# A change to a kernel

A Trainium2 kernel in raw Bass. Each change is traced through the code before it is run; then its result is given, and at the end why.

## The inputs

The reference program's inputs, by name, type and shape:

~~~text
x: float32 [6250, 128]
src: int32 [100000]
dst: int32 [100000]
edge_attr_32: float32 [100000, 32]
edge_weight: float32 [100000]
L0_gnn_W1: float32 [128, 128]
L0_gnn_b1: float32 [128]
L0_gnn_W2: float32 [128, 1]
L0_gnn_b2: float32 [1]
L0_gnn_W4: float32 [128, 128]
L0_gnn_b4: float32 [128]
L1_gnn_W0: float32 [128, 128]
L1_gnn_b0: float32 [128]
L1_gnn_W1: float32 [128, 128]
L1_gnn_b1: float32 [128]
L1_gnn_attention: float32 [2, 4, 32]
L1_gnn_scale: float32 [2, 4, 32]
L1_gnn_offset: float32 [2, 4, 32]
L2_gnn_Wq: float32 [128, 128]
L2_gnn_bq: float32 [128]
L2_gnn_Wk: float32 [128, 128]
L2_gnn_bk: float32 [128]
L2_gnn_Wv: float32 [128, 128]
L2_gnn_bv: float32 [128]
L2_gnn_We: float32 [32, 8]
L2_gnn_be: float32 [8]
L2_gnn_Wo: float32 [128, 128]
L2_gnn_bo: float32 [128]
L2_gnn_ln1_g: float32 [128]
L2_gnn_ln1_b: float32 [128]
L2_gnn_W1: float32 [128, 512]
L2_gnn_b1: float32 [512]
L2_gnn_W2: float32 [512, 128]
L2_gnn_b2: float32 [128]
L2_gnn_ln2_g: float32 [128]
L2_gnn_ln2_b: float32 [128]
L3_gnn_W1: float32 [128, 128]
L3_gnn_a_src1: float32 [4, 32]
L3_gnn_a_dst1: float32 [4, 32]
L3_gnn_b1: float32 [128]
L3_gnn_W2: float32 [128, 128]
L3_gnn_a_src2: float32 [4, 32]
L3_gnn_a_dst2: float32 [4, 32]
L3_gnn_b2: float32 [128]
~~~

## The kernel

This version passes the check below. Parts that the changes do not touch are left out, as marked.

~~~python
import concourse.bass as bass
from concourse import mybir
from contextlib import ExitStack
F32 = mybir.dt.float32
I32 = mybir.dt.int32
BF16 = mybir.dt.bfloat16
ALU = mybir.AluOpType
ACT = mybir.ActivationFunctionType
AX = mybir.AxisListType
N = 6250
E = 100000
D = 128
P = 128
CH = 784
EP = P * CH
B = 14
NG = CH // B
IT = NG // 2
# ... lines 19 to 24 left out
BIG = 1e30
# ... lines 26 to 28 left out
ROW = 132
ITEM = 138
TURN = {0: 0, 2: 1, 3: 2, 4: 3}
HEADS = [1, 4, 8, 4, 4]
HD1 = [129, 33, 17, 33, 33]
FW = [h * d for h, d in zip(HEADS, HD1)]
GW = [256, 136, 264, 136, 136]
VO = [128, 0, 128, 0, 0]
SW = [129, 136, 144, 136, 136]
ZW = [ROW, ROW, ROW, 4, 4]
GMAX, SMAX = max(GW), max(SW)
# ... lines 40 to 44 left out
    def __init__(self, sem, start=0):
        self.sem, self.count = sem, start
    def add(self, by=1):
# ... lines 48 to 50 left out
def build(nc, a, out):
    with ExitStack() as ctx:
        def sb(name, shape, dt=F32):
            return ctx.enter_context(nc.sbuf_tensor(name, shape, dt))
        def sem(name):
            return ctx.enter_context(nc.semaphore(name))
# ... lines 57 to 60 left out
        spread_wide = dram("spread_wide", [EP, ROW])
# ... lines 62 to 69 left out
        by_src = dram("by_src", [EP, ITEM])
        rows = sb("rows", [P, 2 * B * GMAX])
        dstf = sb("dstf", [P, 2, B, ROW])
        sums = sb("sums", [P, 2 * B * SMAX])
# ... lines 74 to 87 left out
        ident = sb("ident", [P, P])
        ones = sb("ones", [P, P])
# ... lines 90 to 98 left out
        b2b = sb("b2b", [P, 1])
        b1c = sb("b1c", [P, 4])
        eps = sb("eps", [P, 2])
        attr = sb("attr", [P, 2, B * 32])
# ... lines 103 to 108 stand in the diff
        mx = sb("mx", [P, 8 * (B + 1)])
        df = sb("df", [P, 8 * (B + 1)])
        ex = sb("ex", [P, 8 * (B + 1)])
        wt = sb("wt", [P, 2, B])
# ... lines 113 to 116 left out
        fixr = sb("fixr", [P, SMAX])
        fixm = sb("fixm", [P, 4, 8])
        fixk = sb("fixk", [P, 16])
        zrow = sb("zrow", [P, ROW])
        chunkf = sb("chunkf", [P, 2])
        firstk = sb("firstk", [P, 1])
        stage = rows[:, 0:KB * GMAX]
        nrows = [sums[:, k * KB * SMAX:(k + 1) * KB * SMAX] for k in range(NS)]
        o = KB * GMAX
        xT = rows[:, o:o + KB * P]
        t1 = rows[:, o + KB * P:o + 2 * KB * P].rearrange("p (b d) -> p b d", d=P)
        t2 = rows[:, o + 2 * KB * P:o + 3 * KB * P].rearrange("p (b d) -> p b d", d=P)
        o += 3 * KB * P
        zsts = [rows[:, o + k * KB * ROW:o + (k + 1) * KB * ROW] for k in range(ZS)]
        slim_at = KB * 136
        x1s = [t2, rows[:, o:o + KB * P].rearrange("p (b d) -> p b d", d=P)]
        yq = rows[:, o + KB * P:o + 2 * KB * P].rearrange("p (b d) -> p b d", d=P)
        dflat = dstf[:, :, :, :].rearrange("p s b d -> p (s b d)")
        hT = dflat[:, 0:4 * KB * P].rearrange("p (c n) -> p c n", c=4)
# ... lines 136 to 150 left out
        numbers_at = 2 * B * ITEM
# ... lines 152 to 165 left out
        highi = dflat[:, 0:CH].bitcast(I32)
        highf = dflat[:, CH:2 * CH]
        lowf = dflat[:, 2 * CH:3 * CH]
        keyf = dflat[:, 3 * CH:4 * CH]
# ... lines 170 to 172 left out
        zeros = sums[:, 0:B * ROW]
        dhotL = [hot_turned(rows, s * ntile // 2, P) for s in range(2)]
        dhotH = [hot_turned(rows, ntile + s * (B * NB // 2), NB) for s in range(2)]
        o = ntile + B * NB
        dlowb = rows[:, o:o + CH // 2].bitcast(BF16)
        dhighb = rows[:, o + CH // 2:o + CH].bitcast(BF16)
        o += CH
        dcnt = rows[:, o:o + NB]
        dincl = rows[:, o + 64:o + 64 + NB]
        begf = rows[:, o + 128:o + 128 + NB]
        dends = rows[:, o + 192:o + 192 + NB]
# ... lines 184 to 190 stand in the diff
        hotH = [hot_turned(rows, 2 * ntile + s * (B * NB // 2), NB) for s in range(2)]
        o = 2 * ntile + B * NB
        picked = rows[:, o:o + B * NB].rearrange("p (b w) -> p b w", w=NB)
        o += B * NB
        lows = [msg[:, 0:ntile].rearrange("p (b c) -> p b c", c=P), rows[:, o:o + ntile].rearrange("p (b c) -> p b c", c=P)]
        hotT = [sums[:, s * ntile:(s + 1) * ntile].rearrange("p (b w) -> p b w", b=B) for s in range(2)]
# ... lines 197 to 204 stand in the diff
        psT = psA[:, 2048:3072]
        psX = psA[:, 3072:4096]
        msgp = psA[:, 0:B * max(FW)]
        gated = psA[:, 2 * D:(B + 2) * D]
        exq = psA[:, B * max(FW):B * max(FW) + 8 * (B + 1)]
        held = psA[:, 2048:2048 + B * D].rearrange("p (b d) -> p b d", d=D)
        heldS = psA[:, 0:B * ROW].rearrange("p (b d) -> p b d", d=ROW)
        seen_at = 2048
        seenf = psA[:, seen_at:seen_at + CH]
        seen = seenf.rearrange("p (w b) -> p w b", b=16)
        earlier = psA[:, seen_at + CH:seen_at + CH + P]
        nodep = psA[:, seen_at + CH + P:seen_at + CH + P + 1]
# ... lines 217 to 223 stand in the diff
        mmO = psMf[:, 0:KB * D].rearrange("p (b d) -> p b d", d=D)
        mmH = psMf[:, 1024:1024 + KB * D].rearrange("p (b d) -> p b d", d=D)
        mmA = psMf[:, 1024 + KB * D:1024 + KB * (D + 8)].rearrange("p (b d) -> p b d", d=8)
        loaded = sem("loaded")
# ... lines 228 to 235 left out
        dbase_sums = sem("dbase_sums")
        attr_ready = sem("attr_ready")
        sort_open = sem("sort_open")
        payload_ready = sem("payload_ready")
# ... lines 240 to 248 stand in the diff
        zero_tile = sem("zero_tile")
        pool_const = sem("pool_const")
        consts = sem("consts")
        ends_ready = sem("ends_ready")
# ... lines 253 to 279 left out
        acc_step = sem("acc_step")
# ... lines 281 to 286 left out
        diag1_ready = sem("diag1_ready")
        diag1_done = sem("diag1_done")
# ... lines 289 to 303 left out
        scores_ready = sem("scores_ready")
        weights_ready = sem("weights_ready")
        sums_ready = sem("sums_ready")
# ... lines 307 to 359 left out
        def _(sp):
# ... lines 361 to 364 left out
            def chunks(tile, name, done):
                flat = a[name]
                for lo, hi in SPLIT:
                    sp.dma_start(tile[lo:hi, 0:CH], flat[lo * CH:hi * CH].rearrange("(p c) -> p c", c=CH)).then_inc(done, 16)
# ... lines 369 to 379 left out
            sp.dma_start(spread_slim.rearrange("(p c) d -> p (c d)", c=CH), sums[:, 0:CH * 4]).then_inc(slim_zeroed, 16)
            sp.dma_start(attr_tail[LASTV:CH, :].rearrange("(p r) d -> p (r d)", p=32), sums[0:32, 0:(CH - LASTV) // 32 * 32]).then_inc(attr_ready, 16)
# ... lines 382 to 388 left out
            low_all = low_rows.rearrange("r c -> (r c)").rearrange("(o n) -> o n", o=1)
            by_chunk = by_src.rearrange("(p c) k -> p c k", c=CH)
            def low_digits(g):
                sp.wait_ge(built, g + 1)
# ... lines 393 to 403 stand in the diff
                at = bass.ds(g * (B * 32), B * 32)
                for lo, hi in SPLIT:
                    sp.dma_start(attr[lo:hi, s, :], a["edge_attr_32"][lo * CH:hi * CH, :].rearrange("(p c) d -> p (c d)", c=CH)[:, at]).then_inc(attr_landed[s], 16)
                sp.dma_start(attr[P - 1:P, s, :], attr_tail.rearrange("(p c) d -> p (c d)", p=1)[:, at]).then_inc(attr_landed[s], 16)
            for ph in range(6):
# ... lines 409 to 437 left out
                if ZW[ph] == 4:
                    sp.dma_start(dflat[:, 0:CH * 4], view.rearrange("p c d -> p (c d)")).then_inc(slim_in, 16)
                if ZW[ph] == ROW:
# ... lines 441 to 447 left out
                    sp.wait_ge(ends1_copied, 1)
                    sp.dma_start(ends_src.rearrange("(b p) o -> b (p o)", p=P), endT).then_inc(ends1_saved, 16)
                if ph == 1:
                    for s in range(2):
# ... lines 452 to 465 stand in the diff
            pool.memset(dsti, N).then_inc(zero_tile, 1)
            pool.wait_ge(zero_tile, 1)
            pool.memset(src[:, :], N).then_inc(zero_tile, 1)
# ... lines 469 to 473 left out
            pool.memset(ident[:, :], 0.0).then_inc(pool_const, 1)
            pool.memset(ones[:, :], 1.0).then_inc(pool_const, 1)
            pool.iota(coli, pattern=[[1, P]], base=0, channel_multiplier=0).then_inc(pool_const, 1)
            pool.iota(fixi[:, 0:2], pattern=[[0, 2]], base=CH, channel_multiplier=CH).then_inc(pool_const, 1)
            pool.memset(sums[:, :], 0.0).then_inc(zeros_ready, 1)
            pool.wait_ge(pool_const, 5)
            pool.affine_select(out=ident[:, :], in_=ident[:, :], compare_op=ALU.not_equal, fill=1.0, base=0,
                               pattern=[[-1, P]], channel_multiplier=1).then_inc(pool_const, 1)
            pool.affine_select(out=tmpm, in_=ones[:, :], compare_op=ALU.is_gt, fill=0.0, base=0,
                               pattern=[[1, P]], channel_multiplier=-1).then_inc(pool_const, 1)
            pool.affine_select(out=tmp2, in_=ones[:, :], compare_op=ALU.is_gt, fill=0.0, base=0,
# ... lines 485 to 509 left out
            for ph in range(6):
# ... lines 511 to 534 left out
                if ph == 1:
                    scatter_edges()
                    pool.wait_ge(firstsrc_ready, 1)
# ... lines 538 to 546 stand in the diff
                        for s in range(2):
                            g = it * 2 + s
                            pool.wait_ge(idx_staged, g + (1 + TURN[ph] * (NG + 2)))
                            pool.wait_ge(rows_used, g + (1 + TURN[ph] * NG))
                            for j in range(B):
                                at = (s * B + j) * GW[ph]
                                pool.indirect_dma_start(rows[:, at:at + GW[ph]], None, table[ph][:, :],
                                                        bass.IndirectOffsetOnAxis(ap=idx[:, s, j:j + 1], axis=0)).then_inc(rows_landed[s], 16)
                    for s in range(2):
                        pool.wait_ge(sums_saved[s], 16 + 16 * IT * (TURN[ph] + 1))
                    pool.wait_ge(fix1_ready, 1)
                k = 2 if ph == 1 else 1
                pool.indirect_dma_start(fixr[:, 0:SW[ph]], None, states[ph][:, :],
                                        bass.IndirectOffsetOnAxis(ap=fixi[:, k:k + 1], axis=0)).then_inc(fix_in, 16)
                pool.wait_ge(fix_ready, ph + 1)
                pool.indirect_dma_start(states[ph][:, :], bass.IndirectOffsetOnAxis(ap=fixi[:, k:k + 1], axis=0),
                                        fixr[:, 0:SW[ph]], None).then_inc(fix_out, 16)
                pool.wait_ge(fix_out, 16 * (ph + 1))
        @block.tensor
        def _(pe):
            def turn(blocks, src_of):
                for b in range(blocks):
                    last = pe.transpose(psT[:, b * P:(b + 1) * P], src_of(b), ident[:, :])
# ... lines 570 to 572 left out
            pe.matmul(dcells, ident[:, :], zrow[:, 0:NB], start=True, stop=True)
            pe.matmul(cells, ident[:, :], zrow[:, 0:NB], start=True, stop=True)
# ... lines 575 to 580 left out
            pe.matmul(dcells, ident[:, :], zrow[:, 0:NB], start=False, stop=True, skip_group_check=True).then_inc(dhist_done, 1)
            pe.wait_ge(dbase_asked, 1)
            pe.matmul(psX[:, 0:NB], tmpm, dcnt, start=True, stop=True)
            pe.matmul(psX[:, 64:64 + NB], ones[:, :], dcnt, start=True, stop=True).then_inc(dbase_sums, 1)
            pe.wait_ge(ends_ready, 1)
            pe.transpose(psX[0:NB, 128:128 + P], dends, ident[:, :]).then_inc(endsT_ready, 1)
            pe.wait_ge(loaded, 16 * LOADS)
            def first_digits():
                pe.wait_ge(diag_ready, 1)
                pe.matmul(psX[:, 0:P], ones[:, :], tA, start=True, stop=True)
                pe.matmul(psX[:, P:2 * P], ones[:, :], tB, start=True, stop=True).then_inc(diag_done, 1)
                pe.wait_ge(keys_ready, 1)
                for b in range(7):
                    m = pe.transpose(psT[0:LB, b * P:(b + 1) * P], lowf[:, b * LB:(b + 1) * LB], ident[:, :])
# ... lines 595 to 601 left out
            def source_bases():
                pe.wait_ge(base_asked, 1)
                pe.matmul(psX[:, 256:256 + NB], tmpm, cnt, start=True, stop=True)
                pe.matmul(psX[:, 320:320 + NB], ones[:, :], cnt, start=True, stop=True).then_inc(base_sums, 1)
                pe.wait_ge(ends1_ready, 1)
                pe.transpose(psT[0:NB, 0:P], endf, ident[:, :]).then_inc(ends1_T, 1)
# ... lines 608 to 612 left out
            def rank_edges():
                pe.wait_ge(built, 3)
                prefixes(0)
                for g in range(NG):
                    s = g % 2
                    pe.wait_ge(cell_ready, g + 1)
                    for lo, hi, at in RANKS:
                        for j in range(lo, hi):
                            t = psA[:, at + (j - lo) * NB:at + (j - lo + 1) * NB]
# ... lines 622 to 630 left out
            for ph in range(5):
# ... lines 632 to 689 left out
                if ph == 0:
                    first_digits()
                    count_sources()
# ... lines 693 to 700 stand in the diff
                            g = it * 2 + s
                            pe.wait_ge(attr_landed[s], it * 48 + 48)
                            pe.wait_ge(attr_copied, g + 1)
                            for q in range(4):
                                w = P if q < 3 else 64
                                m = pe.transpose(psT[0:w, q * P:(q + 1) * P], attr[:, s, q * P:q * P + w], ident[:, :])
# ... lines 707 to 709 left out
                            for q in range(4):
                                w = P if q < 3 else 64
                                m = pe.matmul(psX[:, q * 32:q * 32 + w // 4], attrT[0:w, q * P:(q + 1) * P], Web[0:w, 0:w // 4],
                                              start=True, stop=True)
                            m.then_inc(ebias_done, 1)
                H, F, d1 = HEADS[ph], FW[ph], HD1[ph]
                last = sums[:, (B + B - 1) * SW[ph]:2 * B * SW[ph]]
                pe.wait_ge(sums_ready, NG * (ph + 1))
                if ph == 0:
                    pe.matmul(psX[:, 0:F], chains[0][:, :], last[:, 0:F], start=True, stop=True).then_inc(st_carry, 1)
# ... lines 720 to 722 left out
                for k in range(H // 4):
                    m = pe.matmul(psM[:, k, :], ones[:, :], dflat[:, k * 512:(k + 1) * 512], start=True, stop=True)
                m.then_inc(st_max, 1)
                pe.wait_ge(st_exp, ph)
                for h in range(H):
                    m = pe.transpose(psM[:, 2 + h // 4, h % 4 * P:(h % 4 + 1) * P], dflat[:, 1024 + h * P:1024 + (h + 1) * P], ident[:, :])
                m.then_inc(st_turn, 1)
                pe.wait_ge(st_copy, ph)
                for h in range(H):
                    m = pe.matmul(psX[:, h * d1:(h + 1) * d1], dflat[:, 2048 + h * P:2048 + (h + 1) * P],
                                  last[:, h * d1:(h + 1) * d1], start=True, stop=True)
                m.then_inc(st_carry, 1)
        @block.scalar
        def _(act):
# ... lines 737 to 744 left out
            for k, name in enumerate(BIAS):
                load(bias[:, k, :], a[name].rearrange("(o d) -> o d", o=1).to_broadcast([P, D]))
            load(beb[:, :], a["L2_gnn_be"].rearrange("(o d) -> o d", o=1).to_broadcast([P, 8]))
            load(b2b[:, :], a["L0_gnn_b2"].rearrange("(o d) -> o d", o=1).to_broadcast([P, 1]))
# ... lines 749 to 765 left out
            act.activation(endT, psX[0:NB, 128:128 + P], ACT.Copy).then_inc(ends_copied, 1)
# ... lines 767 to 774 left out
            def payloads():
# ... lines 776 to 778 left out
                for g in range(NG):
# ... lines 780 to 783 left out
                    act.activation(payload[:, s, :, 0:ROW].rearrange("p b (h d) -> p b h d", d=33)[:, :, :, 0:32],
                                   heldS[:, :, 0:D].rearrange("p b (h d) -> p b h d", d=32), ACT.Copy)
                    act.activation(payload[:, s, :, ROW:ROW + 4], heldS[:, :, D:ROW], ACT.Copy).then_inc(held_copied, 1)
                    act.activation(payload[:, s, :, ITEM - 2], ew[:, ce], ACT.Copy)
                    act.activation(payload[:, s, :, ITEM - 1], src[:, ce], ACT.Copy).then_inc(payload_ready, 1)
            def sorted_pass():
                n = 4 * (B + 1)
                def exponentials(g):
# ... lines 792 to 806 stand in the diff
            for ph in range(6):
                def turned():
                    t.add()
# ... lines 810 to 868 left out
                H, d1, F, W = HEADS[ph], HD1[ph], FW[ph], SW[ph]
# ... lines 870 to 878 left out
                for it in range(IT if ph != 1 else 0):
                    for s in range(2):
                        g = it * 2 + s
                        act.wait_ge(scores_ready, g + (1 + ph * NG))
                        if ph == 0:
                            act.activation(ex[:, s * B:(s + 1) * B], ex[:, s * B:(s + 1) * B], ACT.Exp, scale=-1.0, bias=b2b[:, 0:1]).then_inc(gate_ready, 1)
                            act.wait_ge(weights_ready, g + 1)
                            for j in range(B):
                                at = (s * B + j) * GW[0] + D
                                m = act.activation(gated[:, j * D:(j + 1) * D], rows[:, at:at + D], ACT.Copy, scale=wt[:, s, j:j + 1])
# ... lines 889 to 891 left out
                        else:
                            n = H * (B + 1)
                            act.activation(exq[:, 0:n], df[:, 0:n], ACT.Exp).then_inc(weights_ready, 1)
                        act.wait_ge(rows_used, g + (3 + TURN[ph] * NG))
                        act.activation(idx[:, s, :], src[:, bass.ds((g + 2) * B, B)], ACT.Copy).then_inc(idx_staged, 1)
                        act.wait_ge(sums_ready, g + (1 + ph * NG))
                        act.dma_start(states[ph][0:EP, :].rearrange("(p c) w -> p c w", c=CH)[:, bass.ds(g * B, B), :].rearrange("p b w -> p (b w)"),
                                      sums[:, s * B * W:(s + 1) * B * W]).then_inc(sums_saved[s], 16)
# ... lines 900 to 903 left out
                act.activation(dflat[:, 1024:1024 + H * P], dflat[:, 1024:1024 + H * P], ACT.Exp).then_inc(st_exp, 1)
# ... lines 905 to 911 left out
        def _(dve):
            st = Steps(dve_step)
            def link(ins):
                ins.then_inc(dve_step, 1)
                st.add()
                dve.wait_ge(dve_step, st.value())
# ... lines 918 to 924 left out
            def tt(o_, a_, b_, op):
                return dve.tensor_tensor(o_, a_, b_, op)
            def ts(o_, a_, s1, op0, s2=None, op1=None):
                if op1 is None:
                    return dve.tensor_scalar(o_, a_, s1, None, op0)
                return dve.tensor_scalar(o_, a_, s1, s2, op0, op1)
            def cp(o_, a_):
                return dve.tensor_scalar(o_, a_, 1.0, None, ALU.mult)
            def stt(o_, a_, s_, b_, op0, op1):
                return dve.scalar_tensor_tensor(o_, a_, s_, b_, op0, op1)
# ... lines 935 to 942 left out
            dve.memset(sflat[:, 276:280], -BIG).then_inc(consts, 1)
# ... lines 944 to 957 left out
            for g in range(NG):
# ... lines 959 to 961 left out
                tt(dhotH[s], dhighb[:, ce].unsqueeze(1).to_broadcast([P, NB, B]), numbers[:, 0:NB, :], ALU.is_equal).then_inc(dhist_ready, 1)
# ... lines 963 to 988 left out
            def first_edges():
                link(ts(tA, ident[:, :], dstF[:, 0:1], ALU.mult))
                dve.tensor_scalar(tB, ident[:, :], dstF[:, CH - 1:CH], None, ALU.mult).then_inc(diag_ready, 1)
# ... lines 992 to 1007 left out
            def mark_sources(g):
                ce = slice(g * B, (g + 1) * B)
                tt(hotS, lowb[:, ce].unsqueeze(1).to_broadcast([P, P, B]), numbers, ALU.is_equal)
                tt(hotSH, highb[:, ce].unsqueeze(1).to_broadcast([P, NB, B]), numbers[:, 0:NB, :], ALU.is_equal).then_inc(hist_ready, 1)
# ... lines 1012 to 1036 left out
            def build(holds, g):
# ... lines 1038 to 1043 left out
                if g:
                    dve.wait_ge(held_copied, g)
                    dve.wait_ge(dst_landed[s], 16 + 16 * IT + 16 * (g // 2))
# ... lines 1047 to 1052 left out
            def place_edges(holds, g):
# ... lines 1054 to 1068 left out
                cp(place[:, s, :], spot[:, :]).then_inc(place_ready, 1)
                dve.wait_ge(place_ready, g + 1)
            def sort_edges():
                holds = Steps(hold_step, (B - 1) * NG)
                dve.memset(payload[:, :, :, 0:ROW].rearrange("p s b (h d) -> p (s b) h d", d=33)[:, :, :, 32:33], 1.0).then_inc(ones_ready, 1)
                link(dve.memset(seenf, 0.0))
                link(cp(earlier, tmpm))
# ... lines 1076 to 1078 left out
                link(ts(cell[:, :, B], base, 1.0, ALU.mult))
                build(holds, 0)
                dve.wait_ge(zfirst_in, 32)
                dve.wait_ge(dst_landed[0], 16 + 16 * IT)
# ... lines 1083 to 1090 left out
            link(ts(b2b[:, :], b2b[:, :], -1.0, ALU.mult))
# ... lines 1092 to 1104 left out
            def bcol(name):
                return bias[:, bb(name), :].unsqueeze(1).to_broadcast([P, KB, D])
            def h4(ap, h):
                return ap.rearrange("p b (h d) -> p b h d", h=h)
# ... lines 1109 to 1115 left out
            def norm1(t, o_, last=None):
# ... lines 1117 to 1123 left out
                for b in range(KB):
                    m = ts(o_[:, b, :], t[:, b, :], spreadv[:, b, 0:1], ALU.subtract, small[:, 1, b:b + 1], ALU.mult)
# ... lines 1126 to 1129 left out
            def norm(t, tmp, h, o_, last=None):
# ... lines 1131 to 1134 left out
                link(red(sm(0, h), h4(t, h)))
                link(ts(sm(0, h), sm(0, h), 1.0 / n, ALU.mult))
                link(tt(h4(t, h), h4(t, h), sm(0, h).unsqueeze(3).to_broadcast(full), ALU.subtract))
                link(tt(h4(tmp, h), h4(t, h), h4(t, h), ALU.mult))
                ask(red(sm(1, h), h4(tmp, h)))
                link(dve.reciprocal(sm(1, h), sm(1, h)))
                m = tt(h4(o_, h), h4(t, h), sm(1, h).unsqueeze(3).to_broadcast(full), ALU.mult)
# ... lines 1142 to 1145 left out
            def sorted_pass():
                H, d1, F, W = 4, 33, ROW, 136
                n = H * (B + 1)
                e3 = ebuf[:, :].rearrange("p (h c) -> p h c", c=CH)
                fs = Steps(front_step)
                accs = Steps(acc_step, (B - 1) * NG)
                def hb(ap):
                    return ap[:, 0:n].rearrange("p (h b) -> p h b", h=H)
                def front(ins):
                    ins.then_inc(front_step, 1)
# ... lines 1156 to 1278 stand in the diff
                    if ph == 0:
                        for z in zsts:
                            link(dve.memset(z.rearrange("p (b w) -> p b w", w=ROW)[:, :, D:ROW], 0.0))
                    elif ph == 2:
                        link(dve.memset(h4(st4[:, :, D:GW[2]], 8)[:, :, :, 16:17], 1.0))
                    elif ph > 2:
                        link(dve.memset(h4(st4[:, :, 0:132], 4)[:, :, :, 32:33], 1.0))
                if ph > 0:
                    H, d1, F = HEADS[ph - 1], HD1[ph - 1], FW[ph - 1]
                def head(g):
                    dve.wait_ge(nrow_in[g % NS], nrow_at(3, g))
                    R = nrows[g % NS][:, 0:KB * SW[2]].rearrange("p (b w) -> p b w", b=KB)
                    Rh = h4(R[:, :, 0:F], 8)
                    link(ts(sm(2, 8), Rh[:, :, :, 16], 1e-8, ALU.add))
                    link(dve.reciprocal(sm(2, 8), sm(2, 8)))
                    tell(tt(h4(f1, 8), Rh[:, :, :, 0:16], sm(2, 8).unsqueeze(3).to_broadcast([P, KB, 8, 16]), ALU.mult), x)
# ... lines 1295 to 1304 left out
                def outer(g):
# ... lines 1306 to 1316 left out
                def features(g, first=False):
# ... lines 1318 to 1328 left out
                    if ph == 1:
                        link(tt(f1, Xg, R[:, :, D:D + 1].to_broadcast([P, KB, D]), ALU.mult))
                        tell(tt(f1, f1, R[:, :, 0:D], ALU.subtract), usd)
                        link(tt(f2, Ag, indeg[:, grp(g)].unsqueeze(2).to_broadcast([P, KB, D]), ALU.mult))
# ... lines 1333 to 1335 left out
                    if ph == 2:
                        Rh = h4(R[:, :, 0:F], 4)
                        link(ts(sm(2, 4), Rh[:, :, :, 32], 1e-10, ALU.max))
                        link(dve.reciprocal(sm(2, 4), sm(2, 4)))
                        tell(tt(h4(f1, 4), Rh[:, :, :, 0:32], sm(2, 4).unsqueeze(3).to_broadcast([P, KB, 4, 32]), ALU.mult), usd)
# ... lines 1341 to 1344 left out
                        link(stt(f1, f1, 0.5, Xg, ALU.mult, ALU.add))
                        norm(f1, f2, 1, f1, x)
                    if ph in (4, 5):
                        Rh = h4(R[:, :, 0:F], 4)
                        mR = R[:, :, F:F + 4]
# ... lines 1350 to 1353 left out
                        link(tt(small[:, 3, 0:28].rearrange("p (b h) -> p b h", h=4), mR, sm(5, 4), ALU.subtract))
                        ask(tt(small[:, 3, 28:56].rearrange("p (b h) -> p b h", h=4), own, sm(5, 4), ALU.subtract))
# ... lines 1356 to 1358 left out
                        tell(tt(h4(f1, 4), Rh[:, :, :, 0:32], e1.unsqueeze(3).to_broadcast([P, KB, 4, 32]), ALU.mult), usd)
# ... lines 1360 to 1369 left out
                def tables(g):
# ... lines 1371 to 1382 left out
                    scores = mmA if ph == 3 else mm256[:, :, D:D + 8]
# ... lines 1384 to 1452 left out
                H, d1, F, W, V = HEADS[ph], HD1[ph], FW[ph], SW[ph], VO[ph]
                n = H * (B + 1)
                def hb(ap):
                    return ap[:, 0:n].rearrange("p (h b) -> p h b", h=H)
# ... lines 1457 to 1463 left out
                e3 = ebuf[:, :].rearrange("p (h c) -> p h c", c=CH)
                if ph != 1:
                    for s in range(2):
                        dve.wait_ge(sums_saved[s], 16 + 16 * IT * TURN[ph])
# ... lines 1468 to 1489 left out
                def hold(s, j, first=False):
                    prev = held[:, j - 1, :] if j else held[:, B - 1, :]
# ... lines 1492 to 1503 left out
                def turn(it, last):
                    for s in range(2):
# ... lines 1506 to 1508 left out
                        S3 = sums[:, s * B * W:(s + 1) * B * W].rearrange("p (b w) -> p b w", b=B)
                        Sp = sums[:, ((2 - s) * B - 1) * W:(2 - s) * B * W]
                        ce = bass.ds(g * B, B)
                        dve.wait_ge(rows_landed[s], it * (16 * B) + (16 * B + TURN[ph] * IT * 16 * B))
# ... lines 1513 to 1525 left out
                        else:
# ... lines 1527 to 1538 left out
                            def keep_max():
                                dve.wait_ge(sums_saved[s], it * 16 + (16 + 16 * IT * TURN[ph]))
                                link(cp(S3[:, :, F:F + H].rearrange("p b h -> p h b"), hb(mx)[:, :, 1:B + 1]))
# ... lines 1542 to 1546 left out
                            e3x = hb(exq)[:, :, 1:B + 1]
# ... lines 1548 to 1555 left out
                        for j in range(B):
# ... lines 1557 to 1562 left out
                            if j:
                                dve.wait_ge(acc_step, accs.value())
                                prev = S3[:, j - 1, 0:A]
                            else:
                                prev = fixr[:, 0:A] if ph else Sp[:, 0:A]
# ... lines 1568 to 1571 left out
                            else:
                                m.then_inc(sums_ready, 1)
# ... lines 1574 to 1578 left out
                        dve.wait_ge(sums_ready, su.value())
# ... lines 1580 to 1582 left out
                if ph != 1:
                    expect(0, 0)
                    if wide:
                        dve.wait_ge(dst_landed[0], 16 + 16 * IT * ph)
# ... lines 1587 to 1598 left out
                if ph == 0:
                    dve.wait_ge(st_carry, 1)
                    dve.wait_ge(fix_in, 16)
                    dve.tensor_tensor(fixr[:, 0:F], fixr[:, 0:F], psX[:, 0:F], ALU.add).then_inc(fix_ready, 1)
# ... lines 1603 to 1613 left out
                dve.tensor_tensor(vv, vv, fixk[:, 0:H].unsqueeze(2).to_broadcast(three), ALU.subtract).then_inc(st_diff, 1)
# ... lines 1615 to 1617 left out
                dve.tensor_tensor(fixm[:, 1, 0:H], fixk[:, 0:H], fixk[:, 8:8 + H], ALU.subtract).then_inc(fix_pair, 1)
# ... lines 1619 to 1625 left out
                dve.tensor_copy(fixr[:, F:F + H], fixk[:, 8:8 + H]).then_inc(fix_ready, 1)
# ... lines 1627 to 1658 left out
~~~

## The check

Each version is built for the chip and then run in the instruction-level simulator with its race detector on. The run must end, and the outputs must be finite and agree with the reference within bounds. A version can fail by a data race, a semaphore race, a deadlock, NaN or inf, wrong values, a read of memory that it has not written, or a refusal by the build. The simulator fills memory that was never written with NaN and refuses most reads of bytes that still belong to an earlier tile. The race detector takes semaphore waits and drains, with what follows from them, as order. Queue order serves between TensorE's matmuls and transposes, except in the row-tile case below; on another engine it does not order a compute instruction's write after an earlier compute instruction's read, whatever the distance. It also counts as data races, when nothing orders them, two engines on one PSUM bank and 32-partition quadrant, reads included; two matmuls from different row tiles of one tiling mode into one bank and quadrant; and two Pool instructions in which different Q7 cores both read or both write the same 16 partitions, the cores being counted from each operand's start partition. A wait on an engine's compute instruction covers its earlier compute instructions. Most reads of SBUF or PSUM bytes last written under another tensor's name are refused, padding included.

## Change 1, to the kernel above

~~~diff
--- before.py
+++ after.py
@@ -103,6 +103,9 @@
         attrT = sb("attrT", [P, 512])
         idx = sb("idx", [P, 2, B], I32)
         cg = sb("cg", [P, 2, B])
+        cg3 = sb("cg3", [P, 3, B])
+        mx3 = sb("mx3", [P, 3, 4 * (B + 1)])
+        exs = sb("exs", [P, 2, 4 * (B + 1)])
         nf = sb("nf", [P, 8 * (B + 1) + 1])
         sc = sb("sc", [P, 8 * (B + 1)])
         fm = sb("fm", [P, 8 * (B + 1)])
@@ -184,7 +187,9 @@
         dhas = rows[:, o + 256:o + 256 + NB]
         dscr = rows[:, o + 320:o + 320 + NB]
         tA, tB = dflat[:, 0:P], dflat[:, P:2 * P]
-        outer = dflat[:, 512:512 + 2 * ITEM].rearrange("p (e k) -> p e k", k=ITEM)
+        o = (B + 1) * ITEM
+        tA1, tB1 = dflat[:, o:o + P], dflat[:, o + P:o + 2 * P]
+        outer = dflat[:, o + 2 * P:o + 2 * P + 2 * ITEM].rearrange("p (e k) -> p e k", k=ITEM)
         cslast = [outer[:, e, ITEM - 1:ITEM] for e in range(2)]
         hotL = [hot_turned(rows, s * ntile // 2, P) for s in range(2)]
         same = [hot(rows, ntile + s * ntile // 2, P) for s in range(2)]
@@ -197,8 +202,9 @@
         aflat = attr[:, :, :].rearrange("p s k -> p (s k)")
         cell = aflat[:, 0:CH].rearrange("p (w b) -> p w b", b=16)
         payload = ebuf[:, 0:2 * B * ITEM].rearrange("p (s b k) -> p s b k", s=2, b=B)
-        srows = [rows[:, k * (B + 1) * ITEM:(k + 1) * (B + 1) * ITEM].rearrange("p (b k) -> p b k", k=ITEM) for k in range(3)]
-        ssums = [sums[:, 0:B * 136], sums[:, B * 136:2 * B * 136], dflat[:, 1792:1792 + B * 136]]
+        slots = [rows[:, k * (B + 1) * ITEM:(k + 1) * (B + 1) * ITEM] for k in range(3)] + [dflat[:, 0:(B + 1) * ITEM]]
+        srows = [t.rearrange("p (b k) -> p b k", k=ITEM) for t in slots]
+        ssums = [sums[:, s * B * 136:(s + 1) * B * 136] for s in range(2)]
         psA = ctx.enter_context(nc.psum_tensor("psA", [P, 4096], F32))
         psMf = psA[:, 0:2048]
         psM = psMf.rearrange("p (a b) -> p a b", b=512)
@@ -217,7 +223,7 @@
         RANKS = [(0, 10, 3072), (10, B, 3584)]
         cells = psA[:, 3968:3968 + NB]
         dcells = psM[:, 3, 0:NB]
-        exqs = [psA[:, 2560:2560 + 4 * (B + 1)], psA[:, 3584:3584 + 4 * (B + 1)]]
+        exqs = [exs[:, s, :] for s in range(2)]
         w2p = psA[:, 2048 + B * D:2048 + B * D + D]
         mm256 = psMf[:, 0:KB * 256].rearrange("p (b d) -> p b d", d=256)
         mmX = psX[:, 0:KB * D].rearrange("p (b d) -> p b d", d=D)
@@ -240,9 +246,10 @@
         held_copied = sem("held_copied")
         ones_ready = sem("ones_ready")
         keys_in = sem("keys_in")
-        sorted_landed = [sem(f"sorted_landed{k}") for k in range(3)]
-        sorted_used = sem("sorted_used")
-        pass_saved = [sem(f"pass_saved{k}") for k in range(3)]
+        sorted_landed = [sem(f"sorted_landed{k}") for k in range(4)]
+        weighed = sem("weighed")
+        messages_made = sem("messages_made")
+        pass_saved = [sem(f"pass_saved{k}") for k in range(2)]
         front_step = sem("front_step")
         zeroed = sem("zeroed")
         slim_zeroed = sem("slim_zeroed")
@@ -393,11 +400,11 @@
                 sp.dma_start(lows[g % 2].rearrange("p b c -> p (b c)"),
                              low_all[:, g * ntile:(g + 1) * ntile].to_broadcast([P, ntile])).then_inc(low_landed[g % 2], 16)
             def sorted_rows(g):
-                if g >= 3:
-                    sp.wait_ge(sorted_used, g - 2)
+                if g >= 4:
+                    sp.wait_ge(sums_ready, NG + g - 3)
                 lo = g * B - int(g > 0)
-                sp.dma_start(srows[g % 3][:, int(g == 0):B + 1, :].rearrange("p b k -> p (b k)"),
-                             by_chunk[:, lo:(g + 1) * B, :].rearrange("p b k -> p (b k)")).then_inc(sorted_landed[g % 3], 16)
+                sp.dma_start(srows[g % 4][:, int(g == 0):B + 1, :].rearrange("p b k -> p (b k)"),
+                             by_chunk[:, lo:(g + 1) * B, :].rearrange("p b k -> p (b k)")).then_inc(sorted_landed[g % 4], 16)
             def edge_features(g):
                 s = g % 2
                 sp.wait_ge(attr_turned, g + 1)
@@ -452,14 +459,14 @@
                         sp.wait_ge(sort_out[s], 16 * B * IT)
                     sp.dma_start(outer[:, 0, :], by_chunk[:, 0, :]).then_inc(keys_in, 16)
                     sp.dma_start(outer[:, 1, :], by_chunk[:, CH - 1, :]).then_inc(keys_in, 16)
-                    for g in range(3):
+                    for g in range(4):
                         sorted_rows(g)
                     sp.wait_ge(attr_ready, 32)
                     edge_features(0)
                     edge_features(1)
                     for g in range(2, NG):
-                        if g + 1 < NG:
-                            sorted_rows(g + 1)
+                        if g + 2 < NG:
+                            sorted_rows(g + 2)
                         edge_features(g)
         @block.gpsimd
         def _(pool):
@@ -538,9 +545,14 @@
                     pool.wait_ge(ends1_saved, 16)
                     pool.indirect_dma_start(firstk[:, 0:1], None, ends_src[:, :],
                                             bass.IndirectOffsetOnAxis(ap=fixi[:, 2:3], axis=0)).then_inc(first1_end, 16)
+                    for g in range(NG):
+                        pool.wait_ge(weighed, g + 1)
+                        R4 = srows[g % 4][:, 1:B + 1, 0:ROW].rearrange("p b (h d) -> p b h d", h=4)
+                        e3 = exqs[g % 2].rearrange("p (h b) -> p h b", h=4)[:, :, 1:B + 1].rearrange("p h b -> p b h")
+                        pool.tensor_tensor(R4, R4, e3.unsqueeze(3).to_broadcast([P, B, 4, 33]), ALU.mult).then_inc(messages_made, 1)
                     pool.wait_ge(order_ready, 1)
-                    for k in range(3):
-                        pool.wait_ge(pass_saved[k], 16 * -(-(NG - k) // 3))
+                    for s in range(2):
+                        pool.wait_ge(pass_saved[s], 16 * IT)
                 else:
                     pool.wait_ge(tab_saved, 16 * KG * (TURN[ph] + 1))
                     for it in range(IT):
@@ -693,8 +705,8 @@
                 if ph == 1:
                     rank_edges()
                     pe.wait_ge(diag1_ready, 1)
-                    pe.matmul(psX[:, 0:P], ones[:, :], tA, start=True, stop=True)
-                    pe.matmul(psX[:, P:2 * P], ones[:, :], tB, start=True, stop=True).then_inc(diag1_done, 1)
+                    pe.matmul(psX[:, 0:P], ones[:, :], tA1, start=True, stop=True)
+                    pe.matmul(psX[:, P:2 * P], ones[:, :], tB1, start=True, stop=True).then_inc(diag1_done, 1)
                     pe.wait_ge(order_open, 1)
                     for it in range(IT):
                         for s in range(2):
@@ -792,15 +804,16 @@
                     act.wait_ge(scores_ready, NG + g + 1)
                     act.activation(exqs[g % 2], df[:, 0:n], ACT.Exp).then_inc(weights_ready, 1)
                 exponentials(0)
+                exponentials(1)
                 for g in range(NG):
                     act.wait_ge(attr_turned, g + 3)
                     act.activation(attrT[:, 0:3 * P], psT[:, 0:3 * P], ACT.Copy)
                     act.activation(attrT[0:64, 3 * P:4 * P], psT[0:64, 3 * P:4 * P], ACT.Copy).then_inc(attr_copied, 1)
-                    if g < NG - 1:
-                        exponentials(g + 1)
+                    if g < NG - 2:
+                        exponentials(g + 2)
                     act.wait_ge(sums_ready, NG + g + 1)
                     act.dma_start(states[1][0:EP, :].rearrange("(p c) w -> p c w", c=CH)[:, g * B:(g + 1) * B, :].rearrange("p b w -> p (b w)"),
-                                  ssums[g % 3]).then_inc(pass_saved[g % 3], 16)
+                                  ssums[g % 2]).then_inc(pass_saved[g % 2], 16)
             t = Steps(n_t)
             aq = Steps(n_act)
             ff = Steps(n_ff)
@@ -1156,123 +1169,126 @@
                     fs.add()
                 def fronted():
                     dve.wait_ge(front_step, fs.value())
+                def m3(g):
+                    return mx3[:, g % 3, :].rearrange("p (h b) -> p h b", h=H)
                 def chain_flags(g):
-                    R3 = srows[g % 3]
-                    dve.wait_ge(sorted_landed[g % 3], 16 * (g // 3 + 1))
+                    R4 = srows[g % 4]
+                    dve.wait_ge(sorted_landed[g % 4], 16 * (g // 4 + 1))
                     if g:
-                        front(tt(cg[:, g % 2, :], R3[:, 1:B + 1, ITEM - 1], R3[:, 0:B, ITEM - 1], ALU.is_equal))
+                        front(tt(cg3[:, g % 3, :], R4[:, 1:B + 1, ITEM - 1], R4[:, 0:B, ITEM - 1], ALU.is_equal))
                     else:
-                        front(dve.memset(cg[:, 0, 0:1], 0.0))
-                        front(tt(cg[:, 0, 1:B], R3[:, 2:B + 1, ITEM - 1], R3[:, 1:B, ITEM - 1], ALU.is_equal))
+                        front(dve.memset(cg3[:, 0, 0:1], 0.0))
+                        front(tt(cg3[:, 0, 1:B], R4[:, 2:B + 1, ITEM - 1], R4[:, 1:B, ITEM - 1], ALU.is_equal))
                 def chain_costs(g):
                     fronted()
-                    front(ts(hb(nf)[:, :, 1:B + 1], cg[:, g % 2, :].unsqueeze(1).to_broadcast([P, H, B]), -1.0, ALU.add, BIG, ALU.mult))
+                    front(ts(hb(nf)[:, :, 1:B + 1], cg3[:, g % 3, :].unsqueeze(1).to_broadcast([P, H, B]), -1.0, ALU.add, BIG, ALU.mult))
                 def carry_max(g):
-                    front(cp(hb(sc)[:, :, 0], hb(mx)[:, :, B]))
+                    front(cp(hb(sc)[:, :, 0], m3(g - 1)[:, :, B]))
                 def scores(g):
-                    front(cp(hb(sc)[:, :, 1:B + 1], srows[g % 3][:, 1:B + 1, ROW:ROW + 4].rearrange("p b h -> p h b")))
+                    front(cp(hb(sc)[:, :, 1:B + 1], srows[g % 4][:, 1:B + 1, ROW:ROW + 4].rearrange("p b h -> p h b")))
                 def max_so_far(g):
                     fronted()
                     front(dve.tensor_tensor_scan(fm[:, 0:n], nf[:, 0:n], sc[:, 0:n], 0.0, ALU.add, ALU.max))
                 def max_of_all(g):
                     fronted()
-                    front(dve.tensor_tensor_scan(mx[:, 0:n][:, ::-1], nf[:, 1:n + 1][:, ::-1], fm[:, 0:n][:, ::-1], 0.0, ALU.add, ALU.max))
+                    front(dve.tensor_tensor_scan(mx3[:, g % 3, :][:, ::-1], nf[:, 1:n + 1][:, ::-1], fm[:, 0:n][:, ::-1], 0.0, ALU.add, ALU.max))
                 def below_max(g):
                     fronted()
-                    tt(df[:, 0:n], sc[:, 0:n], mx[:, 0:n], ALU.subtract).then_inc(scores_ready, 1)
+                    tt(df[:, 0:n], sc[:, 0:n], mx3[:, g % 3, :], ALU.subtract).then_inc(scores_ready, 1)
                 def keep_max(g):
-                    S3 = ssums[g % 3].rearrange("p (b w) -> p b w", w=W)
-                    if g >= 3:
-                        dve.wait_ge(pass_saved[g % 3], 16 * (g // 3))
-                    front(cp(S3[:, :, F:F + H].rearrange("p b h -> p h b"), hb(mx)[:, :, 1:B + 1]))
+                    S3 = ssums[g % 2].rearrange("p (b w) -> p b w", w=W)
+                    front(cp(S3[:, :, F:F + H].rearrange("p b h -> p h b"), m3(g)[:, :, 1:B + 1]))
                 def weigh(g):
                     e3x = hb(exqs[g % 2])[:, :, 1:B + 1]
                     dve.wait_ge(weights_ready, NG + g + 1)
-                    front(tt(e3x, e3x, srows[g % 3][:, 1:B + 1, ITEM - 2].unsqueeze(1).to_broadcast([P, H, B]), ALU.mult))
-                def messages(g):
-                    eq = hb(exqs[g % 2])
-                    Sp = ssums[(g - 1) % 3][:, (B - 1) * W:B * W]
+                    tt(e3x, e3x, srows[g % 4][:, 1:B + 1, ITEM - 2].unsqueeze(1).to_broadcast([P, H, B]), ALU.mult).then_inc(weighed, 1)
+                def carry_sums(g):
+                    Sp = ssums[1 - g % 2][:, (B - 1) * W:B * W]
+                    dve.wait_ge(weighed, g + 1)
+                    dve.wait_ge(sums_ready, NG + g)
+                    front(tt(fixr[:, 0:F].rearrange("p (h d) -> p h d", h=H), Sp[:, 0:F].rearrange("p (h d) -> p h d", h=H),
+                             hb(exqs[g % 2])[:, :, 0].unsqueeze(2).to_broadcast([P, H, d1]), ALU.mult))
                     fronted()
-                    dve.wait_ge(sums_ready, NG + g)
-                    tt(msgp[:, 0:B * F].rearrange("p (b h d) -> p b h d", b=B, h=H), h4(srows[g % 3][:, 1:B + 1, 0:F], H),
-                       eq[:, :, 1:B + 1].rearrange("p h b -> p b h").unsqueeze(3).to_broadcast([P, B, H, d1]), ALU.mult).then_inc(sorted_used, 1)
-                    front(tt(fixr[:, 0:F].rearrange("p (h d) -> p h d", h=H), Sp[:, 0:F].rearrange("p (h d) -> p h d", h=H),
-                             eq[:, :, 0].unsqueeze(2).to_broadcast([P, H, d1]), ALU.mult))
-                    dve.wait_ge(sorted_used, g + 1)
-                    fronted()
+                    dve.wait_ge(messages_made, g + 1)
+                    if g >= 2:
+                        dve.wait_ge(pass_saved[g % 2], 16 * (g // 2))
                 def add_row(g, j):
-                    S3 = ssums[g % 3].rearrange("p (b w) -> p b w", w=W)
+                    S3 = ssums[g % 2].rearrange("p (b w) -> p b w", w=W)
                     if j:
                         dve.wait_ge(acc_step, accs.value())
                     prev = S3[:, j - 1, 0:F] if j else fixr[:, 0:F]
-                    m = stt(S3[:, j, 0:F], prev, cg[:, g % 2, j:j + 1], msgp[:, j * F:(j + 1) * F], ALU.mult, ALU.add)
+                    m = stt(S3[:, j, 0:F], prev, cg3[:, g % 3, j:j + 1], srows[g % 4][:, j + 1, 0:F], ALU.mult, ALU.add)
                     if j < B - 1:
                         m.then_inc(acc_step, 1)
                         accs.add()
                     else:
                         m.then_inc(sums_ready, 1)
+                def front_of(g):
+                    chain_flags(g)
+                    chain_costs(g)
+                    carry_max(g)
+                    scores(g)
+                    max_so_far(g)
+                    max_of_all(g)
+                    below_max(g)
+                    fronted()
+                    weigh(g)
                 def edge_bias(g):
                     dve.wait_ge(ebias_done, g + 2)
                     tt(e3[:, :, g * B:(g + 1) * B], psX[:, 0:8 * B].rearrange("p (b h) -> p h b", h=8),
                        beb[:, :].unsqueeze(2).to_broadcast([P, 8, B]), ALU.add).then_inc(ebias_kept, 1)
-                link(dve.memset(ssums[2][:, (B - 1) * W:B * W], 0.0))
-                link(dve.memset(mx[:, :], 0.0))
+                link(dve.memset(ssums[1][:, (B - 1) * W:B * W], 0.0))
+                link(dve.memset(mx3[:, :, :], 0.0))
                 dve.wait_ge(keys_in, 32)
                 dve.tensor_copy(fixi[:, 2:3], cslast[0]).then_inc(firstsrc_ready, 1)
-                link(ts(tA, ident[:, :], cslast[0], ALU.mult))
-                dve.tensor_scalar(tB, ident[:, :], cslast[1], None, ALU.mult).then_inc(diag1_ready, 1)
-                chain_flags(0)
-                chain_costs(0)
-                carry_max(0)
-                scores(0)
-                max_so_far(0)
-                max_of_all(0)
-                below_max(0)
-                keep_max(0)
+                link(ts(tA1, ident[:, :], cslast[0], ALU.mult))
+                dve.tensor_scalar(tB1, ident[:, :], cslast[1], None, ALU.mult).then_inc(diag1_ready, 1)
+                front_of(0)
+                front_of(1)
                 dve.wait_ge(diag1_done, 1)
                 chain_masks(1, cslast[0], cslast[1])
                 dve.tensor_copy(chunkf[:, 1:2], cslast[0]).then_inc(order_open, 1)
                 dve.wait_ge(order_open, 1)
-                weigh(0)
                 for g in range(NG):
-                    messages(g)
+                    carry_sums(g)
                     add_row(g, 0)
-                    if g < NG - 1:
-                        chain_flags(g + 1)
-                        add_row(g, 1)
-                        chain_costs(g + 1)
+                    keep_max(g)
+                    add_row(g, 1)
+                    if g < NG - 2:
+                        chain_flags(g + 2)
                         add_row(g, 2)
-                        carry_max(g + 1)
+                        chain_costs(g + 2)
                         add_row(g, 3)
-                        scores(g + 1)
+                        carry_max(g + 2)
                         add_row(g, 4)
-                        max_so_far(g + 1)
+                        scores(g + 2)
                         add_row(g, 5)
+                        max_so_far(g + 2)
                         add_row(g, 6)
-                        max_of_all(g + 1)
                         add_row(g, 7)
+                        max_of_all(g + 2)
                         add_row(g, 8)
-                        below_max(g + 1)
                         add_row(g, 9)
-                        keep_max(g + 1)
+                        below_max(g + 2)
                         add_row(g, 10)
+                        edge_bias(g)
                         add_row(g, 11)
-                        edge_bias(g)
                         add_row(g, 12)
-                        weigh(g + 1)
+                        weigh(g + 2)
                         add_row(g, 13)
                     else:
-                        for j in range(1, B):
+                        edge_bias(g)
+                        for j in range(2, B):
                             add_row(g, j)
-                        edge_bias(g)
                     if g == 4:
                         dve.wait_ge(first1_end, 16)
                         link(tt(chunkf[:, 1:2], firstk[:, 0:1], chunkf[:, 0:1], ALU.min))
                         dve.tensor_scalar(fixi[:, 2:3], chunkf[:, 1:2], -1.0, None, ALU.add).then_inc(order_ready, 1)
                 dve.wait_ge(sums_ready, 2 * NG)
                 dve.wait_ge(ebias_kept, NG + 1)
-                for k in range(3):
-                    dve.wait_ge(pass_saved[k], 16 * -(-(NG - k) // 3))
+                for s in range(2):
+                    dve.wait_ge(pass_saved[s], 16 * IT)
+                link(cp(mx[:, 0:n], mx3[:, (NG - 1) % 3, :]))
             for ph in range(6):
                 if ph < 5:
                     st4 = stage[:, 0:KB * GW[ph]].rearrange("p (b w) -> p b w", b=KB)
~~~

### Trace

1. Hunks in order.
- New SBUF tiles: cg3 [P,3,14], mx3 [P,3,60], exs [P,2,60].
- tA1/tB1 at dflat 2070:2198 and 2198:2326; outer moves from 512 to 2326:2602.
- srows gets a fourth slot, dflat[0:2070]; ssums shrinks to two slots, both in sums.
- exqs moves from PSUM to exs.
- Semaphores: sorted_landed x4, pass_saved x2, weighed and messages_made new, sorted_used gone.
- SP: reload waits on sums_ready, four primes, prefetch distance two.
- Pool: 56 in-place multiplies.
- PE: diagonal operands renamed.
- ACT: exponentials two groups ahead.
- DVE: front part two groups ahead, messages removed, carry_sums added, mx copied at the end.

2. Layout. (B+1)*ITEM = 15*138 = 2070. Three slots in rows take 6210 of 7392 columns. dflat has 2*14*132 = 3696, so slot 3, tA1, tB1 and outer end at 2602, all disjoint. `o` is reassigned by `o = 2 * ntile + B * NB` before its next use. ssums end at 2*14*136 = 3808 of 4032. Growth is (42+180+120)*4 = 1368 bytes per partition, which is small; the total cannot be formed.

3. Does the early DMA into dflat hit the sort's last reads of dstf? The slot 3 prime and outer now cover parts of both dstf halves, read by `build` up to g=55. SP first waits `sort_out[s], 16 * B * IT`. Those scatters carry payload made by ACT from heldS. Their wait on payload_ready is in unprinted lines. With it, the chain is build(55), ACT copy, scatter, sort_out, DMA, and it is ordered. The later prime for phase 2 lies in left-out lines too; the DVE wait for phase 2 exceeds the phase 1 counts by one prime.

4. Does the memset of the last row of ssums[1], sums 3672:3808, meet a live buffer? It runs before `keys_in`. hotT ends at 2*1792 = 3584, and phase 0's saved sums end at 28*129 = 3612. Neither reaches 3672. Whether an unprinted alias lies there is not visible.

5. Row slots. First trips: g=0..3 are primed. At SP loop g=2, sorted_rows(4) waits sums_ready >= NG+1, so group 0 is finished. Middle: sorted_rows(30) waits NG+27, so group 26, same slot 2, is finished. Last: SP g=53 loads row group 55, waiting NG+52, group 51, slot 3. `add_row(g, 13)` increments sums_ready, and DVE has by then waited `messages_made, g + 1`, so Pool's in-place writes and all DVE reads of that slot are covered. sorted_landed[k] has one DMA in flight; the wait 16*(g//4+1) gives 16 for g=3 and 224 for g=55, matching 14 loads per slot.

6. Pool multiply. R4 is [P,14,4,33] with steps 138,33,1; e3 has steps 1,15,0. Three free dimensions, fp32, the shape the removed Vector multiply had. The Trainium skill's PSUM page says GpSimd cannot touch PSUM; exqs is now `exs[:, s, :]` in SBUF, and rows/dflat are SBUF. Both operands start at partition 0, so each Q7 core touches only its own 16 partitions, and in-place elementwise is aligned. Columns written are 0:132, while scores read 132:136, weigh reads 136 and flags read 137. Row 0 of a slot is untouched by Pool and read only at 137. Bytes of exs are written by ACT (all 60 columns) before any read.

7. Could exqs be overwritten early? exponentials(g+2) writes exqs[g%2] after `scores_ready, NG + g + 3`. That increment is below_max(g+2), after add_row(g,9). DVE passed messages_made g+1 in carry_sums(g), so Pool's read of group g is finished, and `fronted()` covers the column 0 read. weigh(g) is covered by its weighed wait. For g=2: scores_ready NG+3 comes in iteration 0, after messages_made >= 1. Closed.

8. df and sc with no extra slots. below_max(1) writes df while ACT may read it for group 0? front_of(0) ends in weigh(0), which waits weights_ready NG+1. In the loop, below_max(g+2) follows weigh(g+1)'s wait NG+g+2. The same wait covers below_max's read of sc before carry_max writes it, since ACT acted on scores_ready. nf is rewritten by chain_costs after max_of_all was waited by fronted.

9. cg3 and mx3. chain_flags(g+2) writes slot (g+2)%3 = (g-1)%3. Its last reader, add_row(g-1,13), is covered by the sums_ready NG+g wait in carry_sums(g). add_row(g) uses g%3, distinct. max_of_all(g+2) overwrites m3(g-1); keep_max(g-1) is a front step waited in carry_sums(g), and carry_max(g) was earlier. keep_max(g) reads m3(g), still intact. carry_max(0) reads mx3 slot 2, zeroed and linked. carry_max(1) reads m3(0), complete.

10. ssums reuse. keep_max and row 0 of group g follow carry_sums(g), with `pass_saved[g % 2], 16 * (g // 2)` for g>=2: g=2 needs 16, g=55 needs 432. Group g-2's DMA is issued after sums_ready NG+g-1, and keep_max(g-2) precedes that increment. carry_sums(g) reads ssums[1-g%2] after sums_ready NG+g. At g=0 it reads the memset zeros and cg3 column 0 is 0. fixr is rewritten only after row 0 of the previous group is covered by that wait. Final waits 16*28 match 28 groups per slot.

11. Deadlock over five queues. Start: DVE front_of(0) needs row slot 0 and ACT exponentials(0); front_of(1) needs exponentials(1), now issued before the ACT loop. Neither needs Pool or PE. diag1 needs tA1/tB1 only. Pool waits weighed 1, already coming; its firstk DMA precedes the loop, so the DVE wait at g==4 for first1_end is met. order_ready is awaited by Pool after the loop only.
Middle, g=20: ACT copies the attributes before exponentials(22), and DVE issues below_max(22) before edge_bias(20), so no ring forms there. DVE needs rows 22, for which SP waits group 18, and attributes 20, issued in that same SP iteration. SP iteration 20 needs group 18 finished, whose attributes were issued in iteration 18. ACT's saving DMA of group 20 waits sums_ready, while DVE's group 22 waits on it later. No cycle.
Last: g=54 and 55 skip the front part, and ACT skips exponentials beyond 55. weighed reaches 56, matching Pool.

12. Is a PSUM bank shared anew? The edge matmuls write psX after order_open, after chain_masks read it. exqs left banks 5 and 7, and msgp is unused in this pass, so conflicts only shrink.

13. Values. Pool forms payload times (exp times weight), the product the removed message had. `link(cp(mx[:, 0:n], mx3[:, (NG - 1) % 3, :]))` takes slot 1, where group 55 wrote, with the old head-by-batch layout of 60 columns. Columns 60:120 of mx are no longer zeroed in this pass; whether phase 2 sets them is in left-out lines. A per-phase reset is plausible but not shown.

14. Weighing. Every new count and slot closes. The riskiest access is Pool's in-place rewrite of a slot that SP reloads and DVE sums; `dve.wait_ge(messages_made, g + 1)` before the rows and `sp.wait_ge(sums_ready, NG + g - 3)` before the reload close it. What remains lies in unprinted aliases of sums and dflat. The forecast is a pass.

Verdict before the run: it passes the check (chance of passing: 82 in 100).

### Result

The version passed the check. It also gave the right result on a Trainium2 chip.

## Why change 1 passed

A near version failed with a data race:

~~~text
RaceCondition: Single-core race (core 0)
WRITE(sums) without proper synchronization with prior op READ(sums) that updates pass_saved0 to 16, but this WRITE only waited on pass_saved0 >= 0. The prior op is SDMA packets on HWDGE queue of Activation (qActDynamicHW) engines 0,1,2,3,4,5,6,7,8,9,10,11,12,13,14,15 (#102 on engine 0).
Prior Instruction I-23665 : ACT DMACopy wait:S[sums_ready]>=57 out=[dt.float32@states136_set:[[106624, 128], [1, 1904]]] in=[dt.float32@sums_set:[[4032, 128], [1, 1904]]] queue=qActDynamicHW mode=Copy oob_is_err=True cce_op=AluOpType.bypass single_packet=False ant_dge_precooked=True  update:S[pass_saved0]+=16
[cut]
~~~

From that version to this one:

~~~diff
--- before.py
+++ after.py
@@ -1198,6 +1198,4 @@
                 def keep_max(g):
                     S3 = ssums[g % 2].rearrange("p (b w) -> p b w", w=W)
-                    if g >= 2:
-                        dve.wait_ge(pass_saved[g % 2], 16 * (g // 2))
                     front(cp(S3[:, :, F:F + H].rearrange("p b h -> p h b"), m3(g)[:, :, 1:B + 1]))
                 def weigh(g):
@@ -1213,4 +1211,6 @@
                     fronted()
                     dve.wait_ge(messages_made, g + 1)
+                    if g >= 2:
+                        dve.wait_ge(pass_saved[g % 2], 16 * (g // 2))
                 def add_row(g, j):
                     S3 = ssums[g % 2].rearrange("p (b w) -> p b w", w=W)
~~~

The pass turns on reuse of the two `ssums` slots. Group g-2's rows may still be being read by the DMA that ACT issues after its `sums_ready` wait (NG+g-1 for that group) when DVE comes to write group g into the same slot. In each trip the first such write is `add_row(g, 0)`, because `keep_max(g)` is called after it. The line that protects it is `dve.wait_ge(pass_saved[g % 2], 16 * (g // 2))` in `carry_sums`, before both: 16 at g=2, 432 at g=55.

The near version had the same wait inside `keep_max`, one call too late. Its message fits: the prior read waits `S[sums_ready]>=57`, which is NG+1, so group 0's save. It reads 1904 = 14*136 columns and brings `pass_saved0` to 16, while the write had waited only on `pass_saved0 >= 0`. The writing instruction is cut from the message; it is likely `add_row(2, 0)`, the first DVE write into `ssums[0]` after group 0.

The deciding rule is the check's: semaphore waits are what order a write after another queue's read. The Trainium skill's DMA page agrees that data movement is finished only at the full 16. The other reuses (row slots, `exqs`, `cg3`, `mx3`) also close on printed waits.

The trace in hindsight. The forecast was right. Step 10 decided it: it put `keep_max` and row 0 of group g after `carry_sums(g)`, with the wait of 16 at g=2 and 432 at g=55, which is exactly what the near version lacked. Step 14 named Pool's in-place rewrite as riskiest instead; that access is closed as well, by `messages_made` and `sums_ready`. Step 3 rested on the unprinted wait on `payload_ready`, step 4 on unprinted aliases of `sums`, and step 13 on a guess that phase 2 resets `mx`. The pass settles these doubts for the outcome, without showing the lines.

To carry over. When an output ring shrinks or its writes are reordered, find the first write of each trip into the reused slot and check that the wait for the DMA that still reads that slot stands before it, not merely before a later write.
